# FFN block mask broadcast moved from TensorE to a DRAM round trip, and the first group's prologue reordered

A Trainium2 kernel in raw Bass, reviewed for correctness before it was run.

## The reference

~~~python
import numpy as np
import jax
import jax.numpy as jnp
def _softmax(x, axis=-1):
    return jax.nn.softmax(x, axis=axis)
def _gelu(x):
    return jax.nn.gelu(x, approximate=True)
def _silu(x):
    return jax.nn.silu(x)
def _sigmoid(x):
    return jax.nn.sigmoid(x)
def _layernorm(x, axis=-1, eps=1e-05):
    m = jnp.mean(x, axis=axis, keepdims=True)
    v = jnp.var(x, axis=axis, keepdims=True)
    return (x - m) / jnp.sqrt(v + eps)
def _scatter_add(tgt, idx, src, axis=0):
    return tgt.at[idx].add(src)
def _segment_sum(src, seg, n):
    return jax.ops.segment_sum(src, seg, n)
kernel_name = 'mk_adaln_attn_ffn_d1_seqx_r4_5d9666'
def setup_inputs(seed: int=0):
    np.random.seed(seed)
    _w = jnp.asarray
    def _rec_inputs():
        import jax
        import jax.numpy as jnp
        _rk = jax.random.key(seed)
        x = -7.109e-05 + 0.9999 * jax.random.normal(jax.random.fold_in(_rk, 1), (32, 64, 512), jnp.float32)
        _lenS = 64 - jax.random.randint(jax.random.fold_in(_rk, 7), (32,), 0, max(1, 64 // 4) + 1, jnp.int32)
        _lenS2 = 64 - jax.random.randint(jax.random.fold_in(_rk, 8), (32,), 0, max(1, 64 // 4) + 1, jnp.int32)
        itok_B_0_7 = jax.random.randint(jax.random.fold_in(_rk, 11), (32,), 0, 8, jnp.int32)
        itok_B_1_198 = jax.random.randint(jax.random.fold_in(_rk, 12), (32,), 1, 199, jnp.int32)
        return (x, itok_B_0_7, itok_B_1_198)
    x, itok_B_0_7, itok_B_1_198 = _rec_inputs()
    def _L0_cond_setup():
        import jax, jax.numpy as jnp
        import numpy as np
        B, C, D, T, N_SUBJECTS = (128, 64, 64, 512, 8)
        key = jax.random.key(seed)
        kx, ks, kw = jax.random.split(key, 3)
        x = jax.random.normal(kx, (B, C, T), dtype=jnp.float32)
        subjects = jax.random.randint(ks, (B,), 0, N_SUBJECTS, dtype=jnp.int64)
        weights = jax.random.normal(kw, (N_SUBJECTS, C, D), dtype=jnp.float32) * (1.0 / C ** 0.5)
        return {'x': x, 'subjects': subjects, 'weights': weights}
    _L0_cond_all = _L0_cond_setup()
    _L0_cond_in = {k: v for k, v in _L0_cond_all.items() if k in ('weights',)}
    del _L0_cond_all
    def _L0_attn_setup():
        import jax, jax.numpy as jnp
        import numpy as np
        H = 16
        KVH = 4
        D = 128
        HID = 512
        EPS = 1e-06
        GROUPS = H // KVH
        def elu_plus_one(x):
            return jax.nn.elu(x) + 1.0
        def _repeat_kv(x, b, s):
            x = x.reshape(b, s, KVH, 1, D)
            x = jnp.broadcast_to(x, (b, s, KVH, GROUPS, D))
            return x.reshape(b, s, H * D)
        def _split_heads(x, b, s, nh):
            return x.reshape(b, s, nh, D).transpose(0, 2, 1, 3)
        key = jax.random.key(seed)
        ks = jax.random.split(key, 8)
        s = 0.02
        return {'hidden_states': jax.random.normal(ks[0], (2, 1024, HID), jnp.float32), 'Wq': jax.random.normal(ks[1], (H * D, HID), jnp.float32) * s, 'bq': jnp.zeros((H * D,), jnp.float32), 'Wk': jax.random.normal(ks[2], (KVH * D, HID), jnp.float32) * s, 'bk': jnp.zeros((KVH * D,), jnp.float32), 'Wv': jax.random.normal(ks[3], (KVH * D, HID), jnp.float32) * s, 'bv': jnp.zeros((KVH * D,), jnp.float32), 'Wo': jax.random.normal(ks[4], (HID, H * D), jnp.float32) * s}
    _L0_attn_all = _L0_attn_setup()
    _L0_attn_in = {k: v for k, v in _L0_attn_all.items() if k in ('Wq', 'bq', 'Wk', 'bk', 'Wv', 'bv', 'Wo')}
    del _L0_attn_all
    def _L0_cond2_setup():
        import jax, jax.numpy as jnp
        import numpy as np
        B, C, T = (128, 64, 512)
        S, D = (200, 64)
        key = jax.random.key(seed)
        k1, k2, k3 = jax.random.split(key, 3)
        x = jax.random.normal(k1, (B, C, T), dtype=jnp.float32)
        conditions = jax.random.randint(k2, (B,), 0, S, dtype=jnp.int64)
        weights = jax.random.normal(k3, (S, C, D), dtype=jnp.float32) / jnp.sqrt(jnp.float32(C))
        return {'x': x, 'conditions': conditions, 'weights': weights}
    _L0_cond2_all = _L0_cond2_setup()
    _L0_cond2_in = {k: v for k, v in _L0_cond2_all.items() if k in ('weights',)}
    del _L0_cond2_all
    def _L0_ffn_setup():
        import jax, jax.numpy as jnp
        import numpy as np
        N_BLOCKS = 16
        BLOCK_SIZE = 128
        TOP_K = N_BLOCKS // 4
        key = jax.random.key(seed)
        k1, k2, k3, k4, k5 = jax.random.split(key, 5)
        in_f, out_f = (512, 2048)
        x = jax.random.normal(k1, (2, 1024, in_f), dtype=jnp.float32)
        Wr = jax.random.normal(k2, (N_BLOCKS, in_f), dtype=jnp.float32) * in_f ** (-0.5)
        br = jnp.zeros((N_BLOCKS,), dtype=jnp.float32)
        W1 = jax.random.normal(k3, (out_f, in_f), dtype=jnp.float32) * in_f ** (-0.5)
        W2 = jax.random.normal(k4, (in_f, out_f), dtype=jnp.float32) * out_f ** (-0.5)
        return {'x': x, 'Wr': Wr, 'br': br, 'W1': W1, 'W2': W2}
    _L0_ffn_all = _L0_ffn_setup()
    _L0_ffn_in = {k: v for k, v in _L0_ffn_all.items() if k in ('Wr', 'br', 'W1', 'W2')}
    del _L0_ffn_all
    return {'x': x, 'itok_B_0_7': itok_B_0_7, 'itok_B_1_198': itok_B_1_198, 'L0_cond_weights': _L0_cond_in['weights'], 'L0_attn_Wq': _L0_attn_in['Wq'], 'L0_attn_bq': _L0_attn_in['bq'], 'L0_attn_Wk': _L0_attn_in['Wk'], 'L0_attn_bk': _L0_attn_in['bk'], 'L0_attn_Wv': _L0_attn_in['Wv'], 'L0_attn_bv': _L0_attn_in['bv'], 'L0_attn_Wo': _L0_attn_in['Wo'], 'L0_cond2_weights': _L0_cond2_in['weights'], 'L0_ffn_Wr': _L0_ffn_in['Wr'], 'L0_ffn_br': _L0_ffn_in['br'], 'L0_ffn_W1': _L0_ffn_in['W1'], 'L0_ffn_W2': _L0_ffn_in['W2']}
def reference(x, itok_B_0_7, itok_B_1_198, L0_cond_weights, L0_attn_Wq, L0_attn_bq, L0_attn_Wk, L0_attn_bk, L0_attn_Wv, L0_attn_bv, L0_attn_Wo, L0_cond2_weights, L0_ffn_Wr, L0_ffn_br, L0_ffn_W1, L0_ffn_W2):
    import jax
    import jax.numpy as jnp
    def _L0_cond_ref(x, subjects, weights):
        import jax, jax.numpy as jnp
        import numpy as np
        B, C, D, T, N_SUBJECTS = (128, 64, 64, 512, 8)
        w = weights[subjects]
        out = jnp.einsum('bct,bcd->bdt', x, w)
        return out
    def _L0_attn_ref(hidden_states, Wq, bq, Wk, bk, Wv, bv, Wo):
        import jax, jax.numpy as jnp
        import numpy as np
        H = 16
        KVH = 4
        D = 128
        HID = 512
        EPS = 1e-06
        GROUPS = H // KVH
        def elu_plus_one(x):
            return jax.nn.elu(x) + 1.0
        def _repeat_kv(x, b, s):
            x = x.reshape(b, s, KVH, 1, D)
            x = jnp.broadcast_to(x, (b, s, KVH, GROUPS, D))
            return x.reshape(b, s, H * D)
        def _split_heads(x, b, s, nh):
            return x.reshape(b, s, nh, D).transpose(0, 2, 1, 3)
        b, s, _ = hidden_states.shape
        q = hidden_states @ Wq.T + bq
        k = hidden_states @ Wk.T + bk
        v = hidden_states @ Wv.T + bv
        k = _repeat_kv(k, b, s)
        v = _repeat_kv(v, b, s)
        q = _split_heads(q, b, s, H)
        k = _split_heads(k, b, s, H)
        v = _split_heads(v, b, s, H)
        sq = elu_plus_one(q)
        sk = elu_plus_one(k)
        kv = jnp.einsum('bhsd,bhse->bhde', sk, v)
        qkv = jnp.einsum('bhsd,bhde->bhse', sq, kv)
        k_sum = sk.sum(axis=2)
        norm = jnp.einsum('bhsd,bhd->bhs', sq, k_sum)
        attn = qkv / (norm[..., None] + EPS)
        attn = attn.transpose(0, 2, 1, 3).reshape(b, s, H * D)
        return attn @ Wo.T
    def _L0_cond2_ref(x, conditions, weights):
        import jax, jax.numpy as jnp
        import numpy as np
        B, C, T = (128, 64, 512)
        S, D = (200, 64)
        w = weights[conditions]
        return jnp.einsum('bct,bcd->bdt', x, w)
    def _L0_ffn_ref(x, Wr, br, W1, W2):
        import jax, jax.numpy as jnp
        import numpy as np
        N_BLOCKS = 16
        BLOCK_SIZE = 128
        TOP_K = N_BLOCKS // 4
        x_shape = x.shape
        in_f = x_shape[-1]
        xf = x.reshape(-1, in_f)
        n = xf.shape[0]
        prob = jax.nn.softmax(xf @ Wr.T + br, axis=-1)
        _, idx = jax.lax.top_k(prob, TOP_K)
        mask = jnp.zeros((n, N_BLOCKS), dtype=xf.dtype)
        mask = mask.at[jnp.arange(n)[:, None], idx].set(1.0)
        W1b = W1.reshape(N_BLOCKS, BLOCK_SIZE, in_f)
        h = jnp.einsum('nf,ibf->nib', xf, W1b)
        h = jax.nn.gelu(h, approximate=False) * mask[:, :, None]
        W2b = W2.reshape(in_f, N_BLOCKS, BLOCK_SIZE)
        y = jnp.einsum('nib,fib->nf', h, W2b)
        return y.reshape(x_shape)
    x = x + _L0_attn_ref(_L0_cond_ref(x, itok_B_0_7, L0_cond_weights), L0_attn_Wq, L0_attn_bq, L0_attn_Wk, L0_attn_bk, L0_attn_Wv, L0_attn_bv, L0_attn_Wo)
    x = x + _L0_ffn_ref(_L0_cond2_ref(x, itok_B_1_198, L0_cond2_weights), L0_ffn_Wr, L0_ffn_br, L0_ffn_W1, L0_ffn_W2)
    return x
_drawn_inputs = setup_inputs
def setup_inputs(seed=0):
    import zlib
    import numpy as np
    out = dict(_drawn_inputs(seed))
    spreads = {'L0_attn_bq': (0.0, 0.8),
     'L0_attn_bk': (0.0, 0.8),
     'L0_attn_bv': (0.0, 0.1),
     'L0_ffn_br': (0.0, 0.1)}
    factors = {'L0_attn_Wq': 5.856, 'L0_attn_Wk': 4.969}
    for name, (base, spread) in spreads.items():
        noise = np.random.default_rng([zlib.crc32(name.encode()), seed]).standard_normal(out[name].shape)
        drawn = base * np.exp(spread * noise) if base else spread * noise
        out[name] = jnp.asarray(drawn.astype(out[name].dtype))
    for name, factor in factors.items():
        out[name] = (out[name] * factor).astype(out[name].dtype)
    return out
~~~

## The kernel before

This version passed the check below.

Parts that the change does not touch are left out, as marked.

~~~python
import concourse.bass as bass
from concourse import mybir
from contextlib import ExitStack
F32 = mybir.dt.float32
F16 = mybir.dt.float16
I32 = mybir.dt.int32
U32 = mybir.dt.uint32
ALU = mybir.AluOpType
ACT = mybir.ActivationFunctionType
AX = mybir.AxisListType
B, C, T = 32, 64, 512
H, KVH, D = 16, 4, 128
GQ = H // KVH
NB, TOPK = 16, 4
KC = T // 128
GB = 8
NG = B // GB
TOK = GB * C
NP = GB // 2
DV = D + 1
WS = 32.0
AS = 16.0
EPS = 1e-6
UNDERFLOW = -104.0
SP_, SQ_, SA_, SF_ = NP, H + NP, KVH * NP, NP + 6 * NP
A_CR = 8
def adaln_attn_ffn(nc, x_d, i1_d, i2_d, cw_d, cw2_d, wq_d, wk_d, wv_d, wo_d, bq_d, bk_d, bv_d,
                   wr_d, br_d, w1_d, w2_d, x1_d, out_d):
    ctx = ExitStack()
    with ctx:
        def sb(name, shape, dt):
            return ctx.enter_context(nc.sbuf_tensor(name, shape, dt))
        def pb(name):
            return ctx.enter_context(nc.psum_tensor(name, [128, 512], F32))
        def sem(name):
            return ctx.enter_context(nc.semaphore(name))
        wa = sb("wa", [128, 2, KC, H * D], F16)
        wb = sb("wb", [128, 2, H, T], F16)
        wk = sb("wk", [128, 2, KC, KVH * D], F16)
        wv = sb("wv", [128, 2, KC, KVH * D], F16)
        wr = sb("wr", [128, 2, KC, NB], F16)
        wr32 = sb("wr32", [128, KC, NB], F32)
        bq = sb("bq", [128, H], F32)
        bq1 = sb("bq1", [128, H], F32)
        bk1 = sb("bk1", [128, KVH * D], F32)
        bv = sb("bv", [128, KVH * D], F32)
        brb = sb("brb", [128, NB], F32)
        negone = sb("negone", [128, 1], F32)
        zero = sb("zero", [128, 1], F32)
        idx = sb("idx", [1, 2, B], I32)
        ident = sb("ident", [128, 128], F32)
        iota = sb("iota", [128, NB], F32)
        stage = sb("stage", [128, 2, 512], F32)
        xin = sb("xin", [128, 2, T], F32)
        xs = sb("xs", [128, 2, 2, T], F16)
        cw = sb("cw", [128, 2, 128], F32)
        cws = sb("cws", [128, 2, 2, 128], F16)
# ... lines 58 to 60 left out
        kf, vf = kvf[:, 0, :], kvf[:, 1, :]
        sk = sb("sk", [128, 2, 2, KVH * D], F16)
        vs = sb("vs", [128, 2, 2, KVH, DV], F16)
        kv = sb("kv", [128, 2, GB, KVH, DV], F16)
        e = sb("e", [128, 2, TOK], F32)
        u = sb("u", [128, 2, TOK], F32)
        sq = sb("sq", [128, 2, 2, GB, GQ, C], F16)
        att = sb("att", [128, 2, 4, 128], F32)
        den = sb("den", [128, 4], F32)
        rden = sb("rden", [128, 4], F32)
        mid = sb("mid", [128, 2, H, TOK], F16)
        xres = sb("xres", [128, 2, T], F32)
        w2s = (kv[:].rearrange("p a b j d -> p (a b j d)")[:, 0:H * T].rearrange("p (h t) -> p h t", h=H),
               sq[:].rearrange("p s a b h c -> p (s a b h c)").rearrange("p (h t) -> p h t", h=H))
        stages = (stage, kvf, e, u)
        wstage = mid[:].rearrange("p a h t -> p (a h t)").bitcast(F32).rearrange("p (c n) -> p c n", n=512)
        lg = sb("lg", [128, NP, NB], F32)
        mx = sb("mx", [128, NP], F32)
        top = sb("top", [128, NP, 8], F32)
        topi = sb("topi", [128, NP, 8], U32)
        topf = sb("topf", [128, NP, 8], F32)
        eq = ku[:, 0:NP * TOPK * NB].rearrange("p (a k n) -> p a k n", a=NP, k=TOPK)
        mask = sb("mask", [128, NP, NB], F32)
        pad = sb("pad", [128, 1], F32)
        maskT = sb("maskT", [NB, TOK], F16)
        sel = sb("sel", [NB, NB, 128], F16)
        Q = [pb(f"Q{i}") for i in range(2)]
        F = [pb(f"F{i}") for i in range(2)]
        M = ctx.enter_context(nc.psum_tensor("M", [128, 2, 512], F32))
        TR = [pb(f"TR{i}") for i in range(2)]
        idx_in = [sem(f"idx_in{i}") for i in range(2)]
        bias_in = sem("bias_in")
        consts_in = sem("consts_in")
        pool_consts = sem("pool_consts")
        dve_consts = sem("dve_consts")
        act_consts = sem("act_consts")
        w_in = [sem(f"w_in{i}") for i in range(4)]
        w_hi = sem("w_hi")
# ... lines 99 to 119 left out
        q_free = [sem(f"q_free{i}") for i in range(2)]
        e_ready = sem("e_ready")
        e_hi = sem("e_hi")
        e_free = sem("e_free")
        heads_free = sem("heads_free")
        m_free = sem("m_free")
        t_free = sem("t_free")
        mid_hi = sem("mid_hi")
        tr_free = sem("tr_free")
        o_free = sem("o_free")
        res_in = [sem(f"res_in{i}") for i in range(2)]
        stored = [sem(f"stored{i}") for i in range(2)]
        routed = sem("routed")
        lg_read = sem("lg_read")
        dve_own = sem("dve_own")
        masked = sem("masked")
        maskT_ps = sem("maskT_ps")
        maskT_sb = sem("maskT_sb")
        spread = sem("spread")
        CONDS = [("cond", p, 0) for p in range(NP)]
        KVS = [("kv", p, n) for p in range(NP) for n in range(4)]
        PROJ = [(w, p, 0) for p in range(NP) for w in ("k", "v")]
        STEADY = CONDS + PROJ[:4] + KVS[:4] + PROJ[4:6] + KVS[4:8] + PROJ[6:8] + KVS[8:]
        FIRST = CONDS[:2] + PROJ[:2] + CONDS[2:] + STEADY[6:]
        def bank(order, use):
            kind, p, n = use
            if kind == "kv" and order is FIRST:
                return (M[:, 0, :], M[:, 1, :], TR[0], TR[1])[n], 2 + n
            i = {"cond": p % 2, "k": 0, "v": 1, "kv": n % 2}[kind]
            return F[i], i
        def read(order, kind, p, n=0):
            return order.index((kind, p, n)) + 1
        def bank_read(order, kind, p, n=0):
            at = order.index((kind, p, n))
            same = [i for i in range(at) if bank(order, order[i])[1] == bank(order, order[at])[1]]
            return same[-1] + 1 if same else None
        UNITS = [(w, k, 0) for w in range(2) for k in range(0, KC, 2)]
        UNITS += [(2, k, j) for j in range(KVH) for k in range(0, KC, 2)] + [(3, h, 0) for h in range(0, H, 2)]
        W_Q, W_O, W_ALL = 4, 12, 20
        S_1, S_ALL = 8, 16
        def unit_at(v, part):
            w, rows, cols = UNITS[v]
            if w == 3:
                return wb[:, part, rows:rows + 2, :]
            return (wk, wv, wa)[w][:, part, rows:rows + 2, cols * 512:(cols + 1) * 512]
        def late_unit_at(v, part):
            if v < S_1:
                return wa[:, part, 2 * (v % 2):2 * (v % 2) + 2, v // 2 * 512:(v // 2 + 1) * 512]
            return w2s[part][:, 2 * (v - S_1):2 * (v - S_1) + 2, :]
        PASSES = ((0, 0), (0, 1), (1, 0))
        block = ctx.enter_context(nc.Block())
        @block.sync
        def _(sp):
# ... lines 173 to 175 left out
            def load_x(g, p, layer):
# ... lines 177 to 184 left out
                if isinstance(g, int) and g == 0 and p == 0:
                    sp.wait_ge(idx_in[0], 16)
                    sp.wait_ge(pool_consts, 1)
                for h in range(2):
                    i = sp.value_load(idx[0:1, layer, bass.ds(t + h, 1)], min_val=0, max_val=n - 1)
# ... lines 190 to 229 left out
            for n, (b_sb, b_d) in enumerate(((bk1, bk_d), (bv, bv_d))):
                sp.dma_start(b_sb[:], b_d.rearrange("(a n) -> a n", a=1).to_broadcast([128, 512])).then_inc(bias_in, 16)
                load_x(0, 2 + n, 0)
            sp.dma_start(bq[:], bq_d).then_inc(consts_in, 16)
            sp.dma_start(brb[:], br_d.rearrange("(a n) -> a n", a=1).to_broadcast([128, NB])).then_inc(consts_in, 16)
            sp.dma_start(wr32[:], wr_d.rearrange("(k p) n -> p k n", p=128)).then_inc(consts_in, 16)
            for q in range(2, 10):
                load_weights(q)
            sp.dma_start(idx[0:1, 1, :], i2_d.rearrange("(a n) -> a n", a=1)).then_inc(idx_in[1], 16)
            sp.wait_ge(idx_in[1], 16)
            with sp.Fori(0, NG - 1) as g:
                body(g, 0, 0)
            body(NG - 1, 0, 1)
            with sp.Fori(NG, 2 * NG - 1) as g:
                body(g, 1, 1)
            body(2 * NG - 1, 1, None)
            for q in stored:
                sp.wait_ge(q, 16 * (4 * NG + 1))
        @block.gpsimd
        def _(pool):
            pool.memset(cw[:], 0.0).then_inc(pool_consts, 1)
            pool.memset(ident[:], 0.0).then_inc(pool_consts, 1)
            pool.memset(sel[:], 0.0).then_inc(pool_consts, 1)
            pool.iota(iota[:], pattern=[[1, NB]], base=0, channel_multiplier=0,
                      allow_small_or_imprecise_dtypes=True).then_inc(pool_consts, 1)
            pool.wait_ge(pool_consts, 4)
            pool.affine_select(out=ident[:], in_=ident[:], compare_op=ALU.not_equal, fill=1.0, base=0,
                               pattern=[[-1, 128]], channel_multiplier=1).then_inc(pool_consts, 1)
            pool.affine_select(out=sel[:], in_=sel[:], compare_op=ALU.not_equal, fill=1.0, base=0,
                               pattern=[[-1, NB], [0, 128]], channel_multiplier=1).then_inc(pool_consts, 1)
            def x_split(g, p):
                s = p % 2
                pool.wait_ge(x_hi, g * NP + p + 1)
                pool.tensor_tensor(xs[:, s, 1, :], xin[:, s, :], xs[:, s, 0, :], ALU.subtract)
                pool.tensor_tensor(cws[:, s, 1, :], cw[:, s, :], cws[:, s, 0, :], ALU.subtract).then_inc(x_lo, 1)
            def kv_split(g, p):
                s = p % 2
                pool.wait_ge(sk_hi, g * NP + p + 1)
                pool.tensor_tensor(sk[:, s, 1, :], kf, sk[:, s, 0, :], ALU.subtract).then_inc(sk_lo, 1)
                pool.wait_ge(vs_hi, g * NP + p + 1)
                pool.tensor_tensor(vs[:, s, 1, :, 0:D], vf.rearrange("p (h d) -> p h d", h=KVH),
                                   vs[:, s, 0, :, 0:D], ALU.subtract).then_inc(vs_lo, 1)
            x_split(0, 0)
# ... lines 273 to 275 left out
            for p in range(NP):
                kv_split(0, p)
            with pool.Fori(0, NG - 1) as g:
                for p in range(NP):
                    x_split(g + 1, p)
                for p in range(NP):
                    kv_split(g + 1, p)
            for p in range(NP):
                x_split(NG, p)
            with pool.Fori(NG, 2 * NG - 1) as g:
                for p in range(NP):
                    x_split(g + 1, p)
        @block.scalar
        def _(act):
# ... lines 290 to 295 left out
            def x_high(g, p):
# ... lines 297 to 301 left out
                nc.scalar.activation(cws[:, s, 0, :], cw[:, s, :], ACT.Copy).then_inc(x_hi, 1)
            def cond_high(g, p):
                act.wait_ge(cond_done, g * NP + p + 1)
                if not (isinstance(g, int) and g == 0):
# ... lines 306 to 324 left out
            def kvprod_high(g, p, order=STEADY):
                for n in range(4):
                    jj, b = n // 2, n % 2
                    act.wait_ge(kv_done, 4 * (g * NP + p) + n + 1)
                    act.wait_ge(heads_free, SA_ * g + A_CR)
                    nc.scalar.activation(kv[:, 0, 2 * p + b, 2 * jj:2 * jj + 2, :],
                                         bank(order, ("kv", p, n))[0][:, 0:2 * DV].rearrange("p (j d) -> p j d", j=2), ACT.Copy).then_inc(kv_hi, 1)
# ... lines 332 to 338 left out
            def q_high(g, h):
                act.wait_ge(e_ready, H * g + h + 1)
                act.wait_ge(heads_free, SA_ * g + 4 * (h // GQ) - 4 + A_CR)
                nc.scalar.activation(sq[:, (h // GQ) % 2, 0, :, h % GQ, :],
                                     e[:, h % 2, :].rearrange("p (b s) -> p b s", b=GB), ACT.Copy).then_inc(e_hi, 1)
            def mid_high(g, n):
                j, i = n // NP, n % NP
                act.wait_ge(t_free, SA_ * g + n + 3)
                act.wait_ge(o_free, NP * g + 1)
                for b in range(2):
# ... lines 349 to 352 left out
            def fetch(v):
# ... lines 354 to 363 left out
                act.dma_start(stages[v % 4][:], w_d[rows * 128:(rows + 2) * 128, cols * 512:(cols + 1) * 512]
                              .rearrange("(k p) n -> p k n", p=128)).then_inc(st_in[v % 4], 16)
            def late_high(v0, v1):
                for v in range(v0, v1):
                    if v:
# ... lines 369 to 372 left out
                    if v == S_1:
                        act.wait_ge(heads_free, SA_ * NG + A_CR)
                    nc.scalar.activation(late_unit_at(v, 0), stages[v % 4][:], ACT.Copy, scale=WS).then_inc(st_hi, 1)
            def body_a(g, nxt, f):
# ... lines 377 to 421 left out
                        v_high(g + 1, p, f)
                        kvprod_high(g + 1, p - 1)
                    kvprod_high(g + 1, 3)
                else:
                    late_high(2, 3)
                    mid_high(g, 13)
                    late_high(3, 4)
                    mid_high(g, 14)
                    late_high(4, 6)
                    mid_high(g, 15)
                    late_high(6, 11)
                    mask_high(g + 1)
                    late_high(11, S_ALL)
                    act.wait_ge(st_lo, S_ALL)
            def mask_high(g):
                act.wait_ge(maskT_ps, g - NG + 1)
                if not (isinstance(g, int) and g == NG):
                    act.wait_ge(spread, NB * (g - NG))
                nc.scalar.activation(maskT[:], M[0:NB, 1, :], ACT.Copy).then_inc(maskT_sb, 1)
            def gelu_read(g, h):
                s = h % 2
                act.wait_ge(q_done, H * g + h + 1)
                act.wait_ge(e_free, H * g + h + 1)
                nc.scalar.activation(e[:, s, :], Q[s][:], ACT.Gelu, bias=zero[:], scale=1.0 / WS).then_inc(q_free[s], 1)
            def gelu_high(g, h):
                act.wait_ge(e_ready, H * g + h + 1)
                act.wait_ge(o_free, NP * g + 1)
                nc.scalar.activation(mid[:, 0, h, :], e[:, h % 2, :], ACT.Copy).then_inc(e_hi, 1)
            def body_b(g, more):
                for h in range(H):
                    gelu_read(g, h)
                    if h:
                        gelu_high(g, h - 1)
                    if more and h in (8, 9):
                        x_high(g + 1, h - 8)
                    if more and h in (14, 15):
                        x_high(g + 1, h - 12)
                gelu_high(g, H - 1)
                if more:
                    for p in range(NP):
                        cond_high(g + 1, p)
                    mask_high(g + 1)
            def weight_high(v0, v1):
                for v in range(v0, v1):
                    act.wait_ge(w_in[v // 2 % 4], 16 * (v // 8 + 1))
                    c = 2 * v % 16
                    nc.scalar.activation(unit_at(v, 0), wstage[:, c:c + 2, :], ACT.Copy, scale=WS).then_inc(w_hi, 1)
            weight_high(0, 1)
            x_high(0, 0)
            x_high(0, 1)
            weight_high(1, 2)
            cond_high(0, 0)
            cond_high(0, 1)
            weight_high(2, 4)
            x_high(0, 2)
            x_high(0, 3)
            k_expo(0, 0, 0, FIRST)
            k_high(0, 0)
            v_high(0, 0, 0, FIRST)
            cond_high(0, 2)
            cond_high(0, 3)
            constants()
            for p in range(1, NP):
                v = 5 * p - 1
                weight_high(v, v + 1)
                k_expo(0, p, 0, FIRST)
                weight_high(v + 1, v + 2)
                k_high(0, p)
                if p < 3:
                    weight_high(v + 2, v + 3)
                v_high(0, p, 0, FIRST)
                kvprod_high(0, p - 1, FIRST)
                if p < 3:
                    weight_high(v + 3, v + 5)
            kvprod_high(0, 3, FIRST)
            weight_high(16, W_ALL)
            with act.Fori(0, NG - 1) as g:
                body_a(g, 0, (g + 1) * SF_)
            body_a(NG - 1, 1, SF_ * NG)
            with act.Fori(NG, 2 * NG - 1) as g:
                body_b(g, True)
            body_b(2 * NG - 1, False)
        @block.vector
        def _(dve):
            own = [0]
            def step(ins):
                own[0] += 1
                ins.then_inc(dve_own, 1)
# ... lines 510 to 512 left out
            dve.sem_inc(m_free, 1)
            dve.sem_inc(tr_free, 2)
            nc.vector.memset(negone[:], -1.0).then_inc(dve_consts, 1)
            nc.vector.memset(zero[:], 0.0).then_inc(dve_consts, 1)
# ... lines 517 to 531 left out
            def k_bias(g, p):
                dve.wait_ge(k_done, g * NP + p + 1)
                nc.vector.scalar_tensor_tensor(out=ku[:], in0=F[0][:], scalar=1.0 / WS, in1=bk1[:],
                                               op0=ALU.mult, op1=ALU.add).then_inc(f_read, 1)
            def v_bias(g, p):
                dve.wait_ge(v_done, g * NP + p + 1)
                if not (isinstance(g, int) and g == 0 and p == 0):
                    dve.wait_ge(vs_lo, g * NP + p)
                nc.vector.scalar_tensor_tensor(out=vf, in0=F[1][:], scalar=1.0 / WS, in1=bv[:],
                                               op0=ALU.mult, op1=ALU.add).then_inc(f_read, 1)
            def k_max(g, p):
                dve.wait_ge(k_exp, g * NP + p + 1)
# ... lines 544 to 552 left out
            def q_max(g, h):
                s = h % 2
                dve.wait_ge(q_free[s], (SQ_ // 2) * g + h // 2 + 2)
                nc.vector.scalar_tensor_tensor(out=e[:, s, :], in0=e[:, s, :], scalar=1.0, in1=u[:, s, :],
                                               op0=ALU.min, op1=ALU.max).then_inc(e_ready, 1)
            def q_low(g, h):
                dve.wait_ge(e_hi, H * g + h + 1)
# ... lines 560 to 562 left out
            def normalise(g, n, at):
                dve.wait_ge(heads_free, SA_ * g + n + 1 + A_CR)
                den_ps = M[:, :, D:2 * DV:DV]
                nc.vector.tensor_scalar(den[:].rearrange("p (a b) -> p a b", a=2), den_ps, EPS, 1.0 / AS,
                                        ALU.add, ALU.mult).then_inc(dve_own, 1)
                dve.wait_ge(dve_own, at + 2 * n + 1)
                nc.vector.reciprocal(rden[:], den[:]).then_inc(dve_own, 1)
                dve.wait_ge(dve_own, at + 2 * n + 2)
                dve.wait_ge(t_free, SA_ * g + n + 1)
                nc.vector.tensor_tensor(att[:, n % 2, :, :].rearrange("p (a b) d -> p a b d", a=2),
                                        M[:, :, 0:2 * DV].rearrange("p a (b d) -> p a b d", b=2)[:, :, :, 0:D],
                                        rden[:].rearrange("p (a b) -> p a b", a=2).unsqueeze(3).to_broadcast([128, 2, 2, D]),
                                        ALU.mult).then_inc(m_free, 1)
            def mid_low(g, n):
                j, i = n // NP, n % NP
                dve.wait_ge(mid_hi, SA_ * g + n + 1)
                for b in range(2):
                    at = (slice(GQ * j, GQ * j + GQ), slice((2 * i + b) * C, (2 * i + b + 1) * C))
                    last = nc.vector.tensor_tensor(mid[:, 1, at[0], at[1]],
                                                   TR[n % 2][:, b * 256:(b + 1) * 256].rearrange("p (h s) -> p h s", h=GQ),
                                                   mid[:, 0, at[0], at[1]], ALU.subtract)
                last.then_inc(tr_free, 1)
            def add_res(g, p, scale):
                s = p % 2
                dve.wait_ge(o_free, NP * g + p + 2)
                dve.wait_ge(res_in[s], 16 * (2 * g + p // 2 + 1))
                nc.vector.scalar_tensor_tensor(out=xres[:, s, :], in0=Q[s][:], scalar=scale, in1=xres[:, s, :],
                                               op0=ALU.mult, op1=ALU.add).then_inc(q_free[s], 1)
            def body_a(g, nxt):
                at = 2 * SA_ * g
# ... lines 593 to 658 left out
            def late_low(v0, v1):
                for v in range(v0, v1):
                    dve.wait_ge(st_hi, v + 1)
                    nc.vector.scalar_tensor_tensor(out=late_unit_at(v, 1), in0=stages[v % 4][:], scalar=WS,
                                                   in1=late_unit_at(v, 0), op0=ALU.mult, op1=ALU.subtract).then_inc(st_lo, 1)
            R_OWN = 3 + 2 * NP + 2
            def route(g, at):
                dve.wait_ge(routed, g - NG + 1)
                nc.vector.scalar_tensor_tensor(out=lg[:], in0=M[:, 0, 0:NP * NB].rearrange("p (a n) -> p a n", a=NP),
                                               scalar=1.0, in1=brb[:].unsqueeze(1).to_broadcast([128, NP, NB]),
                                               op0=ALU.mult, op1=ALU.add).then_inc(lg_read, 1)
                dve.wait_ge(lg_read, g - NG + 1)
                nc.vector.tensor_reduce(mx[:], lg[:], AX.X, ALU.max).then_inc(dve_own, 1)
                dve.wait_ge(dve_own, at + 1)
                nc.vector.tensor_tensor(lg[:], lg[:], mx[:].unsqueeze(2).to_broadcast([128, NP, NB]), ALU.subtract)\
                    .then_inc(dve_own, 1)
                dve.wait_ge(dve_own, at + 2)
# ... lines 676 to 684 left out
                dve.wait_ge(dve_own, at + 3 + 2 * NP)
                nc.vector.tensor_copy(topf[:], topi[:]).then_inc(dve_own, 1)
                dve.wait_ge(dve_own, at + 4 + 2 * NP)
                for p in range(NP):
                    last = nc.vector.tensor_tensor(eq[:, p, :, :], topf[:, p, 0:TOPK].unsqueeze(2).to_broadcast([128, TOPK, NB]),
                                                   iota[:].unsqueeze(1).to_broadcast([128, TOPK, NB]), ALU.is_equal)
                last.then_inc(dve_own, 1)
                dve.wait_ge(dve_own, at + 5 + 2 * NP)
                nc.vector.tensor_reduce(mask[:], eq.rearrange("p a k n -> p a n k"), AX.X, ALU.add).then_inc(masked, 1)
            def gelu_mask(g, h):
                s = h % 2
                dve.wait_ge(q_free[s], (SQ_ // 2) * g + h // 2 + 2)
                dve.wait_ge(spread, NB * (g - NG) + h + 1)
                nc.vector.tensor_tensor(e[:, s, :], e[:, s, :], TR[s][:], ALU.mult).then_inc(e_ready, 1)
            def gelu_low(g, h):
                dve.wait_ge(e_hi, H * g + h + 1)
                nc.vector.tensor_tensor(mid[:, 1, h, :], e[:, h % 2, :], mid[:, 0, h, :], ALU.subtract).then_inc(e_free, 1)
            def body_b(g, more):
                for h in range(H):
                    gelu_mask(g, h)
                    if h:
                        gelu_low(g, h - 1)
                gelu_low(g, H - 1)
                if more:
                    for p in range(NP):
                        cond_low(g + 1, p)
                for p in range(NP):
                    add_res(g, p, 1.0 / WS)
                    if more and p == 0:
                        route(g + 1, 2 * SA_ * NG + R_OWN * (g + 1 - NG))
            def weight_low(v0, v1):
                for v in range(v0, v1):
                    dve.wait_ge(w_hi, v + 1)
                    c = 2 * v % 16
                    nc.vector.scalar_tensor_tensor(out=unit_at(v, 1), in0=wstage[:, c:c + 2, :], scalar=WS,
                                                   in1=unit_at(v, 0), op0=ALU.mult, op1=ALU.subtract).then_inc(w_lo, 1)
            weight_low(0, 2)
            cond_low(0, 0)
            cond_low(0, 1)
            bias_one()
            weight_low(2, 4)
            k_bias(0, 0)
            k_max(0, 0)
            v_bias(0, 0)
            cond_low(0, 2)
            cond_low(0, 3)
            router_low()
            for p in range(1, NP):
                v = 5 * p - 1
                k_bias(0, p)
                weight_low(v, v + 1)
                k_max(0, p)
                weight_low(v + 1, v + 2)
                v_bias(0, p)
                if p < 3:
                    weight_low(v + 2, v + 3)
                kvprod_low(0, p - 1, FIRST)
                if p < 3:
                    weight_low(v + 3, v + 5)
            kvprod_low(0, 3, FIRST)
            weight_low(16, W_ALL)
            with dve.Fori(0, NG - 1) as g:
                body_a(g, 0)
            body_a(NG - 1, 1)
            with dve.Fori(NG, 2 * NG - 1) as g:
                body_b(g, True)
            body_b(2 * NG - 1, False)
        @block.tensor
        def _(pe):
            pe.sem_inc(heads_free, A_CR)
            pe.sem_inc(t_free, 2)
            pe.sem_inc(o_free, 1)
            def product(out, lhs, rhs, k, n):
                for q, (a, b) in enumerate(PASSES):
                    last = nc.tensor.matmul(out, lhs(a), rhs(b), start=(k == 0 and q == 0),
                                            stop=(k == n - 1 and q == len(PASSES) - 1))
                return last
            def cond(g, p, f, order=STEADY):
                s = p % 2
                pe.wait_ge(x_lo, g * NP + p + 1)
                if order is STEADY:
                    pe.wait_ge(f_read, f + p - 1)
                elif p >= 2:
                    pe.wait_ge(f_read, bank_read(order, "cond", p))
                for k in range(KC):
                    last = product(F[s][:, k * 128:(k + 1) * 128], lambda a: xs[:, s, a, k * 128:(k + 1) * 128],
                                   lambda b: cws[:, s, b, :], 0, 1)
                last.then_inc(cond_done, 1)
            def project(g, p, n, f, order=STEADY):
                pe.wait_ge(f_read, f + max(read(order, "cond", p), bank_read(order, "kv"[n], p)))
                for k in range(KC):
                    last = product(F[n][:], lambda a: hT[:, a, k, p * 128:(p + 1) * 128],
# ... lines 777 to 792 left out
            def wide(g, h, w1=False):
                pe.wait_ge(q_free[h % 2], (SQ_ // 2) * g + h // 2 + 1)
                if h % 4 == 0:
                    if w1:
                        pe.wait_ge(st_lo, h // 2 + 2)
                    else:
                        pe.wait_ge(w_lo, W_Q + h // 2 + 2)
                for k in range(KC):
                    last = product(Q[h % 2][:], lambda a: wa[:, a, k, h * D:(h + 1) * D], lambda b: hT[:, b, k, :], k, KC)
                last.then_inc(q_done, 1)
            def heads(g, n):
                j, i = n // NP, n % NP
                pe.wait_ge(e_free, H * g + GQ * j + GQ - 1 + 3)
                pe.wait_ge(m_free, SA_ * g + n + 1)
                for b in range(2):
                    for t in range(2):
# ... lines 809 to 812 left out
            def turn(g, n):
                pe.wait_ge(m_free, SA_ * g + n + 2)
                pe.wait_ge(tr_free, SA_ * g + n + 1)
                for t in range(4):
                    last = nc.tensor.transpose(TR[n % 2][:, t * 128:(t + 1) * 128], att[:, n % 2, t, :], ident[:])
                last.then_inc(t_free, 1)
            def output(g, p, c, w2=False):
                if c == 0:
                    pe.wait_ge(q_free[p % 2], (SQ_ // 2) * g + H // 2 + p // 2 + 1)
                if not w2:
                    pe.wait_ge(w_lo, W_O + 2 * (c + 1))
                    pe.wait_ge(tr_free, SA_ * g + NP * c + p + 3)
                elif p == 0:
                    pe.wait_ge(st_lo, S_1 + 2 * (c + 1))
# ... lines 827 to 832 left out
            def router(g):
                if not (isinstance(g, int) and g == NG):
                    pe.wait_ge(lg_read, g - NG)
                else:
                    pe.wait_ge(m_free, SA_ * NG + 1)
                for p in range(NP):
                    for k in range(KC):
                        last = product(M[:, 0, p * NB:(p + 1) * NB], lambda a: hT[:, a, k, p * 128:(p + 1) * 128],
                                       lambda b: wr[:, b, k, :], k, KC)
                last.then_inc(routed, 1)
            def turn_mask(g):
                pe.wait_ge(masked, g - NG + 1)
                if not (isinstance(g, int) and g == NG):
                    pe.wait_ge(maskT_sb, g - NG)
                for p in range(NP):
                    last = nc.tensor.transpose(M[0:NB, 1, p * 128:(p + 1) * 128], mask[:, p, :], ident[:])
                last.then_inc(maskT_ps, 1)
            def spread_mask(g, h):
                if h == 0:
                    pe.wait_ge(maskT_sb, g - NG + 1)
                    pe.wait_ge(tr_free, SA_ * NG + 2)
                pe.wait_ge(e_ready, H * g + h - 1)
                nc.tensor.matmul(TR[h % 2][:], sel[:, h, :], maskT[:], start=True, stop=True).then_inc(spread, 1)
            def body_a(g, nxt, f):
                for h in range(H):
                    wide(g, h)
                    if h == 5:
                        pe.wait_ge(f_read, f)
                    if h >= 5:
                        heads(g, h - 5)
                    if h >= 6:
                        turn(g, h - 6)
                    if h in (13, 14):
                        cond(g + 1, h - 13, f)
                output(g, 0, 0)
                heads(g, 11)
                turn(g, 10)
                output(g, 0, 1)
                cond(g + 1, 2, f)
                heads(g, 12)
                turn(g, 11)
                output(g, 0, 2)
                cond(g + 1, 3, f)
                heads(g, 13)
                turn(g, 12)
                if nxt == 0:
# ... lines 879 to 888 left out
                    for p in range(NP):
# ... lines 890 to 892 left out
                        for n in range(4):
                            kv_product(g + 1, p, n, f)
                            if p < 3 and (p, n) != (2, 3):
                                output(g, p + 1, n)
                            if (p, n) == (3, 0):
# ... lines 898 to 907 left out
                    turn(g, 15)
                    output(g, 1, 3)
                    pe.wait_ge(f_read, f + NP)
                    router(g + 1)
                    for p in (2, 3):
                        for c in range(4):
                            output(g, p, c)
                        if p == 2:
                            turn_mask(g + 1)
            def body_b(g, more, f):
                for h in range(H):
                    wide(g, h, w1=True)
                    spread_mask(g, h)
                    if more and h in (13, 14):
                        cond(g + 1, h - 13, f)
                for p in range(NP):
                    for c in range(4):
                        output(g, p, c, w2=True)
                        if more and p == 0 and c < 2:
                            cond(g + 1, 2 + c, f)
                    if more and p == 0:
                        pe.wait_ge(f_read, f + NP)
                        router(g + 1)
                    if more and p == 1:
                        turn_mask(g + 1)
            cond(0, 0, 0, FIRST)
            cond(0, 1, 0, FIRST)
            pe.wait_ge(w_lo, 2)
            project(0, 0, 0, 0, FIRST)
            pe.wait_ge(w_lo, W_Q)
            project(0, 0, 1, 0, FIRST)
            cond(0, 2, 0, FIRST)
            cond(0, 3, 0, FIRST)
            pe.wait_ge(pool_consts, 6)
            pe.wait_ge(dve_consts, 5)
            for p in range(NP):
                if p + 1 < NP:
                    project(0, p + 1, 0, 0, FIRST)
                    project(0, p + 1, 1, 0, FIRST)
                for n in range(4):
                    kv_product(0, p, n, 0, FIRST)
            with pe.Fori(0, NG - 1) as g:
                body_a(g, 0, (g + 1) * SF_)
            body_a(NG - 1, 1, SF_ * NG)
            with pe.Fori(NG, 2 * NG - 1) as g:
                body_b(g, True, SF_ * NG + NP * (g + 1 - NG))
            body_b(2 * NG - 1, False, None)
_SHAPE = (B, C, T)
def kernel(**inputs):
    import numpy as _np
    import concourse.bacc as _bacc
    from concourse import mybir as _mybir
    from concourse.bass_utils import run_bass_kernel_spmd as _run
    nc = _bacc.Bacc("TRN2", target_bir_lowering=False, num_devices=1)
    arr = {k: _np.asarray(v) for k, v in inputs.items()}
    laid = {
        "x": arr["x"], "i1": arr["itok_B_0_7"], "i2": arr["itok_B_1_198"],
        "cw": arr["L0_cond_weights"], "cw2": arr["L0_cond2_weights"],
        "wq": arr["L0_attn_Wq"].T, "wk": arr["L0_attn_Wk"].T, "wv": arr["L0_attn_Wv"].T, "wo": arr["L0_attn_Wo"].T,
        "bq": arr["L0_attn_bq"].reshape(H, D).T, "bk": arr["L0_attn_bk"], "bv": arr["L0_attn_bv"],
        "wr": arr["L0_ffn_Wr"].T, "br": arr["L0_ffn_br"], "w1": arr["L0_ffn_W1"].T, "w2": arr["L0_ffn_W2"].T,
    }
    arrays, args = {}, []
    for name, a in laid.items():
        a = _np.ascontiguousarray(a)
        arrays[f"in_{name}_dram"] = a
        args.append(nc.dram_tensor(f"in_{name}_dram", a.shape, _mybir.dt.from_np(a.dtype), kind="ExternalInput").ap())
    args.append(nc.dram_tensor("x1_dram", _SHAPE, _mybir.dt.float32, kind="Internal").ap())
    args.append(nc.dram_tensor("out_0_dram", _SHAPE, _mybir.dt.float32, kind="ExternalOutput").ap())
    adaln_attn_ffn(nc, *args)
    r = _run(nc, [arrays], core_ids=[0])
    return r.results[0]["out_0_dram"]
~~~

## The change

The per-block mask of the FFN phase no longer goes through sixteen selector matmuls per group into PSUM. ScalarE stores the transposed mask `maskT` to a small DRAM tensor. Four broadcast DMAs then bring it back onto all 128 partitions, into the space of `wk` and `wv`, whose weights are no longer needed, so VectorE multiplies from SBUF. The prologue interleaves weight splitting with the first group's projections in a new order, so that the conditioning products and the V bias need not wait behind the K activation. In the FFN phase, two conditioning products move one output chunk later.

~~~diff
--- before.py
+++ after.py
@@ -24,9 +24,9 @@
 UNDERFLOW = -104.0
 SP_, SQ_, SA_, SF_ = NP, H + NP, KVH * NP, NP + 6 * NP
 A_CR = 8
 def adaln_attn_ffn(nc, x_d, i1_d, i2_d, cw_d, cw2_d, wq_d, wk_d, wv_d, wo_d, bq_d, bk_d, bv_d,
-                   wr_d, br_d, w1_d, w2_d, x1_d, out_d):
+                   wr_d, br_d, w1_d, w2_d, x1_d, mask_d, out_d):
     ctx = ExitStack()
     with ctx:
         def sb(name, shape, dt):
             return ctx.enter_context(nc.sbuf_tensor(name, shape, dt))
@@ -82,9 +82,9 @@
         eq = ku[:, 0:NP * TOPK * NB].rearrange("p (a k n) -> p a k n", a=NP, k=TOPK)
         mask = sb("mask", [128, NP, NB], F32)
         pad = sb("pad", [128, 1], F32)
         maskT = sb("maskT", [NB, TOK], F16)
-        sel = sb("sel", [NB, NB, 128], F16)
+        maskb = tuple(w[:].rearrange("p a k n -> p (a k) n") for w in (wk, wv))
         Q = [pb(f"Q{i}") for i in range(2)]
         F = [pb(f"F{i}") for i in range(2)]
         M = ctx.enter_context(nc.psum_tensor("M", [128, 2, 512], F32))
         TR = [pb(f"TR{i}") for i in range(2)]
@@ -134,9 +134,10 @@
         dve_own = sem("dve_own")
         masked = sem("masked")
         maskT_ps = sem("maskT_ps")
         maskT_sb = sem("maskT_sb")
-        spread = sem("spread")
+        mask_out = sem("mask_out")
+        mask_in = [sem(f"mask_in{i}") for i in range(4)]
         CONDS = [("cond", p, 0) for p in range(NP)]
         KVS = [("kv", p, n) for p in range(NP) for n in range(4)]
         PROJ = [(w, p, 0) for p in range(NP) for w in ("k", "v")]
         STEADY = CONDS + PROJ[:4] + KVS[:4] + PROJ[4:6] + KVS[4:8] + PROJ[6:8] + KVS[8:]
@@ -248,16 +249,13 @@
         @block.gpsimd
         def _(pool):
             pool.memset(cw[:], 0.0).then_inc(pool_consts, 1)
             pool.memset(ident[:], 0.0).then_inc(pool_consts, 1)
-            pool.memset(sel[:], 0.0).then_inc(pool_consts, 1)
             pool.iota(iota[:], pattern=[[1, NB]], base=0, channel_multiplier=0,
                       allow_small_or_imprecise_dtypes=True).then_inc(pool_consts, 1)
-            pool.wait_ge(pool_consts, 4)
+            pool.wait_ge(pool_consts, 3)
             pool.affine_select(out=ident[:], in_=ident[:], compare_op=ALU.not_equal, fill=1.0, base=0,
                                pattern=[[-1, 128]], channel_multiplier=1).then_inc(pool_consts, 1)
-            pool.affine_select(out=sel[:], in_=sel[:], compare_op=ALU.not_equal, fill=1.0, base=0,
-                               pattern=[[-1, NB], [0, 128]], channel_multiplier=1).then_inc(pool_consts, 1)
             def x_split(g, p):
                 s = p % 2
                 pool.wait_ge(x_hi, g * NP + p + 1)
                 pool.tensor_tensor(xs[:, s, 1, :], xin[:, s, :], xs[:, s, 0, :], ALU.subtract)
@@ -430,15 +428,26 @@
                     late_high(4, 6)
                     mid_high(g, 15)
                     late_high(6, 11)
                     mask_high(g + 1)
-                    late_high(11, S_ALL)
+                    late_high(11, 14)
+                    mask_broadcast(g + 1)
+                    late_high(14, S_ALL)
                     act.wait_ge(st_lo, S_ALL)
             def mask_high(g):
                 act.wait_ge(maskT_ps, g - NG + 1)
                 if not (isinstance(g, int) and g == NG):
-                    act.wait_ge(spread, NB * (g - NG))
+                    act.wait_ge(mask_out, 16 * (g - NG))
                 nc.scalar.activation(maskT[:], M[0:NB, 1, :], ACT.Copy).then_inc(maskT_sb, 1)
+                act.wait_ge(maskT_sb, g - NG + 1)
+                act.wait_ge(e_ready, H * g)
+                act.dma_start(mask_d, maskT[:]).then_inc(mask_out, 16)
+            def mask_broadcast(g):
+                act.wait_ge(mask_out, 16 * (g - NG + 1))
+                for q in range(4):
+                    act.dma_start(maskb[q // 2][:, q % 2 * 4:q % 2 * 4 + 4, :].rearrange("p n t -> p (n t)"),
+                                  mask_d[4 * q:4 * q + 4, :].rearrange("(a n) t -> a (n t)", a=1)
+                                  .to_broadcast([128, 4 * TOK])).then_inc(mask_in[q], 16)
             def gelu_read(g, h):
                 s = h % 2
                 act.wait_ge(q_done, H * g + h + 1)
                 act.wait_ge(e_free, H * g + h + 1)
@@ -460,8 +469,9 @@
                 if more:
                     for p in range(NP):
                         cond_high(g + 1, p)
                     mask_high(g + 1)
+                    mask_broadcast(g + 1)
             def weight_high(v0, v1):
                 for v in range(v0, v1):
                     act.wait_ge(w_in[v // 2 % 4], 16 * (v // 8 + 1))
                     c = 2 * v % 16
@@ -475,27 +485,27 @@
             weight_high(2, 4)
             x_high(0, 2)
             x_high(0, 3)
             k_expo(0, 0, 0, FIRST)
+            cond_high(0, 2)
+            cond_high(0, 3)
             k_high(0, 0)
             v_high(0, 0, 0, FIRST)
-            cond_high(0, 2)
-            cond_high(0, 3)
             constants()
             for p in range(1, NP):
-                v = 5 * p - 1
-                weight_high(v, v + 1)
+                v = W_Q + 4 * (p - 1)
+                weight_high(v, v + 2)
                 k_expo(0, p, 0, FIRST)
-                weight_high(v + 1, v + 2)
+                if p < 3:
+                    weight_high(v + 2, v + 3)
                 k_high(0, p)
                 if p < 3:
-                    weight_high(v + 2, v + 3)
+                    weight_high(v + 3, v + 4)
                 v_high(0, p, 0, FIRST)
                 kvprod_high(0, p - 1, FIRST)
-                if p < 3:
-                    weight_high(v + 3, v + 5)
+            weight_high(14, 17)
             kvprod_high(0, 3, FIRST)
-            weight_high(16, W_ALL)
+            weight_high(17, W_ALL)
             with act.Fori(0, NG - 1) as g:
                 body_a(g, 0, (g + 1) * SF_)
             body_a(NG - 1, 1, SF_ * NG)
             with act.Fori(NG, 2 * NG - 1) as g:
@@ -693,10 +703,11 @@
                 nc.vector.tensor_reduce(mask[:], eq.rearrange("p a k n -> p a n k"), AX.X, ALU.add).then_inc(masked, 1)
             def gelu_mask(g, h):
                 s = h % 2
                 dve.wait_ge(q_free[s], (SQ_ // 2) * g + h // 2 + 2)
-                dve.wait_ge(spread, NB * (g - NG) + h + 1)
-                nc.vector.tensor_tensor(e[:, s, :], e[:, s, :], TR[s][:], ALU.mult).then_inc(e_ready, 1)
+                if h % 4 == 0:
+                    dve.wait_ge(mask_in[h // 4], 16 * (g - NG + 1))
+                nc.vector.tensor_tensor(e[:, s, :], e[:, s, :], maskb[h // 8][:, h % 8, :], ALU.mult).then_inc(e_ready, 1)
             def gelu_low(g, h):
                 dve.wait_ge(e_hi, H * g + h + 1)
                 nc.vector.tensor_tensor(mid[:, 1, h, :], e[:, h % 2, :], mid[:, 0, h, :], ALU.subtract).then_inc(e_free, 1)
             def body_b(g, more):
@@ -723,27 +734,30 @@
             cond_low(0, 1)
             bias_one()
             weight_low(2, 4)
             k_bias(0, 0)
+            v_bias(0, 0)
             k_max(0, 0)
-            v_bias(0, 0)
             cond_low(0, 2)
             cond_low(0, 3)
             router_low()
             for p in range(1, NP):
-                v = 5 * p - 1
+                v = W_Q + 4 * (p - 1)
+                if p == 1:
+                    weight_low(v, v + 2)
                 k_bias(0, p)
-                weight_low(v, v + 1)
+                if p > 1:
+                    weight_low(v, v + 2)
                 k_max(0, p)
-                weight_low(v + 1, v + 2)
+                if p < 3:
+                    weight_low(v + 2, v + 3)
                 v_bias(0, p)
                 if p < 3:
-                    weight_low(v + 2, v + 3)
+                    weight_low(v + 3, v + 4)
                 kvprod_low(0, p - 1, FIRST)
-                if p < 3:
-                    weight_low(v + 3, v + 5)
+            weight_low(14, 17)
             kvprod_low(0, 3, FIRST)
-            weight_low(16, W_ALL)
+            weight_low(17, W_ALL)
             with dve.Fori(0, NG - 1) as g:
                 body_a(g, 0)
             body_a(NG - 1, 1)
             with dve.Fori(NG, 2 * NG - 1) as g:
@@ -846,14 +860,8 @@
                     pe.wait_ge(maskT_sb, g - NG)
                 for p in range(NP):
                     last = nc.tensor.transpose(M[0:NB, 1, p * 128:(p + 1) * 128], mask[:, p, :], ident[:])
                 last.then_inc(maskT_ps, 1)
-            def spread_mask(g, h):
-                if h == 0:
-                    pe.wait_ge(maskT_sb, g - NG + 1)
-                    pe.wait_ge(tr_free, SA_ * NG + 2)
-                pe.wait_ge(e_ready, H * g + h - 1)
-                nc.tensor.matmul(TR[h % 2][:], sel[:, h, :], maskT[:], start=True, stop=True).then_inc(spread, 1)
             def body_a(g, nxt, f):
                 for h in range(H):
                     wide(g, h)
                     if h == 5:
@@ -916,16 +924,15 @@
                             turn_mask(g + 1)
             def body_b(g, more, f):
                 for h in range(H):
                     wide(g, h, w1=True)
-                    spread_mask(g, h)
                     if more and h in (13, 14):
                         cond(g + 1, h - 13, f)
                 for p in range(NP):
                     for c in range(4):
                         output(g, p, c, w2=True)
-                        if more and p == 0 and c < 2:
-                            cond(g + 1, 2 + c, f)
+                        if more and p == 0 and c in (1, 2):
+                            cond(g + 1, 1 + c, f)
                     if more and p == 0:
                         pe.wait_ge(f_read, f + NP)
                         router(g + 1)
                     if more and p == 1:
@@ -937,9 +944,9 @@
             pe.wait_ge(w_lo, W_Q)
             project(0, 0, 1, 0, FIRST)
             cond(0, 2, 0, FIRST)
             cond(0, 3, 0, FIRST)
-            pe.wait_ge(pool_consts, 6)
+            pe.wait_ge(pool_consts, 4)
             pe.wait_ge(dve_consts, 5)
             for p in range(NP):
                 if p + 1 < NP:
                     project(0, p + 1, 0, 0, FIRST)
@@ -972,8 +979,9 @@
         a = _np.ascontiguousarray(a)
         arrays[f"in_{name}_dram"] = a
         args.append(nc.dram_tensor(f"in_{name}_dram", a.shape, _mybir.dt.from_np(a.dtype), kind="ExternalInput").ap())
     args.append(nc.dram_tensor("x1_dram", _SHAPE, _mybir.dt.float32, kind="Internal").ap())
+    args.append(nc.dram_tensor("mask_dram", (NB, TOK), _mybir.dt.float16, kind="Internal").ap())
     args.append(nc.dram_tensor("out_0_dram", _SHAPE, _mybir.dt.float32, kind="ExternalOutput").ap())
     adaln_attn_ffn(nc, *args)
     r = _run(nc, [arrays], core_ids=[0])
     return r.results[0]["out_0_dram"]
~~~

## The check

The check is the build for the chip, then a run in the instruction-level simulator with its race detector on. The run must end, and the outputs must be finite and agree with the reference within bounds. The ways it can end:

A. it passes
B. a data race: two accesses to the same memory (SBUF, PSUM or DRAM) that nothing orders, a PSUM bank conflict among them
C. a semaphore race: a wait that different increments can meet, or an increment or clear that is not ordered with a wait and can change what the wait sees
D. deadlock or hang: instructions wait on each other for ever, whether the build finds the cycle, the simulator stops, or the run times out
E. NaN or inf turns up in an output or on the way
F. wrong values: finite, but they differ from the reference by more than the check allows
G. a read of memory that was never written or still holds another tile's data, or an access out of bounds
H. the build refuses the kernel: no space, an operand or instruction that the hardware rules do not allow, or a check of the builder such as low-precision accumulation
I. the chip stops the program with an error

## The review, before the run

**Reuse of `wk`/`wv` as `maskb`.** The last readers are the `project` matmuls of group NG-1, run inside `body_a(NG-2)`. VectorE waits on `k_done`/`v_done` for them. The chain then runs through `masked`, `turn_mask`, `maskT_ps` and ScalarE's `mask_high`, and only then to the broadcast DMAs. `body_a(NG-1, 1)` projects no further group. Safe.

**Rewriting `maskb` each group.** `mask_high(g+1)` waits `act.wait_ge(e_ready, H * g)` with g+1, that is 16(g+1). `q_max` and `gelu_mask` each add 16 per group, so this value means `gelu_mask(g, 15)` has finished reading. At NG the wait is 64, already reached in the attention phase. Safe.

**`mask_d` in DRAM.**
- Read after write: `act.wait_ge(mask_out, 16 * (g - NG + 1))` precedes the loads.
- Write after read: `gelu_mask` at h = 0, 4, 8, 12 waits for all four `mask_in`. `e_ready` then reaches ScalarE before the next store.

**`maskT`.** The copy waits for the earlier store on `mask_out`. The store waits for the copy's own `maskT_sb`, so ScalarE order alone is not trusted. Safe.

**Semaphore values.** `mask_out` and each `mask_in[q]` have one DMA in flight, and each wait is a full multiple of 16. The Trainium skill's DMA page says only the full count proves that the data landed. No wait can be met by another transfer's increments.

**Indices.** For h = 4q+n, the DMA writes `maskb[q//2]` at row 4(q%2)+n. The reader uses `maskb[h//8][:, h%8, :]`, the same place. `wk` viewed as [128, 8, 512] fits TOK = 512. The source rows merge into a contiguous [1, 2048], broadcast the same way as the bias loads. F32 times F16 in SBUF, both from partition 0, is legal.

**Lost waits on TensorE.** `spread_mask` held TensorE to `e_ready` and `tr_free`. TR has no other user in the FFN phase, and `wide` is still gated by `q_free`. `output` with `w2=True` must wait on `e_free` in lines not shown. Block 15's `gelu_low` was never implied by `spread_mask`, so that wait must be explicit. This is the place that deserves the least trust.

**`mask` overwritten by the next `route`.** It follows `routed`, which follows the earlier transposes on TensorE. Safe.

**Constants.** Pool now does three increments, then one `affine_select`, making four. The waits were changed to 3 and 4. The `cw` memset is still first, so SP's wait for 1 holds.

**Prologue, `f_read` order.** FIRST is c0, c1, k0, v0, c2, c3, k1, v1, and so on. VectorE still increments in that order, because `k_max` does not increment `f_read`. `cond(0,2)` needs 3 (`k_bias`). `cond(0,3)` needs 4 (`v_bias`), which now runs before `k_max` and needs only TensorE. ScalarE's earlier `cond_high(0,2)` and `cond_high(0,3)` therefore cannot close a cycle. `k_max` needs only `k_expo`, which precedes them.

**Weight units.** Both engines cover 4–7, 8–11, 12–13, 14–16 and 17–19, once each and in order. At p=1 `weight_low(4, 6)` precedes `k_bias`, and ScalarE issues `weight_high(4, 6)` before `k_expo` waits on that bias. For p>1 `k_bias` comes first and needs no new weight. Eight staging slots recycle in order: the last load needs units 10 and 11, which finish at p=2. No deadlock.

**Moved `cond` in `body_b`.** c = 1, 2 gives p = 2, 3. The waits f+1 and f+2 are met by `cond_low(g+1, 0)` and `cond_low(g+1, 1)`, which depend on no output. The router still waits f+NP.

**Split `late_high`.** 11–13 then 14–15, with only a DMA wait between. The stage buffers are untouched by the mask.

**Numerics.** The mask is 0 or 1 and exact in F16, so results should be unchanged.

Chances: A 87%, B 4%, C 2%, D 3%, E 0.5%, F 1%, G 0.5%, H 1.5%, I 0.5%.

Forecast: A

## The result

The version passed the check.

## Why

The pass settles that no access race, stuck wait or wrong value showed under the simulator and its race detector. Why each place holds is read from the code. The slips named below are not run.

**The masks take over `wk` and `wv`.** The first broadcast follows `maskT_ps`, raised by `turn_mask(NG)` on TensorE, after the last projections in TensorE's order. That product also depends on `route(NG)`, after VectorE has waited on the last `k_done` and `v_done`.

**Overwriting the masks each group.** ScalarE waits `act.wait_ge(e_ready, H * g)`. For group g+1 this is 16(g+1), the count after `gelu_mask(g, 15)`. In `body_b` the line is a second guard: `gelu_high(g, H - 1)` already waits `H * g + h + 1` with h = 15, the same number, earlier on ScalarE. The new mask also comes only after `route(g + 1)`, which stands behind `gelu_low(g, H - 1)` in VectorE's order, and that waits for `gelu_high(g, H - 1)`. A broadcast placed before that `gelu_high` call would therefore wait for ever on `mask_out`, not overwrite blocks still being read.

**`maskT` and `mask_d`.** `act.wait_ge(maskT_sb, g - NG + 1)` holds the store until the copy into `maskT` is complete. Without it the DMA could read `maskT` while the copy is in flight. `act.wait_ge(mask_out, 16 * (g - NG + 1))` puts the loads after the store. The next copy into `maskT` waits for `16 * (g - NG)` with its own, larger g, so the previous store has left.

**Four semaphores for four loads.** `mask_in[q]` has one DMA in flight and VectorE waits for `16 * (g - NG + 1)`. One shared semaphore with waits at 16, 32, 48 and 64 would have mixed the partial increments of four transfers, and 16 would not have shown that blocks 0–3 had landed.

**Indices.** Block h = 4q + n is written at `maskb[q // 2]`, row `q % 2 * 4` + n, and read at `maskb[h // 8][:, h % 8, :]`. For h = 13, q is 3 and n is 1: tensor 1, row 5, on both sides.

**Constants.** Pool now gives three increments, waits for 3, and gives a fourth. TensorE waits for 4. Leaving 6 there would have stopped TensorE for ever.

**Prologue.** `cond(0, 2)` and `cond(0, 3)` need `f_read` 3 and 4, from `k_bias(0, 0)` and `v_bias(0, 0)`. In ScalarE's order `k_expo(0, 0, 0, FIRST)` stands before `cond_high(0, 2)`, and in VectorE's order `v_bias(0, 0)` now stands before `k_max(0, 0)`. Had `cond_high(0, 3)` stood before `k_expo`, with `v_bias` behind `k_max`, a cycle would close. ScalarE would wait for `cond(0, 3)`, that for `v_bias`, `v_bias` would stand behind `k_max`, and `k_max` would wait for `k_expo`.

**Weight units.** Both engines split units 4–7, 8–11, 12–13, 14–16 and 17–19. That makes 20 with the first four, which is `W_ALL`.

**Not settled.** The waits of `output` on `e_free`, the slot waits of the weight loads and any further `pool_consts` waits stand in lines left out. The pass speaks for them but does not show them. Nothing printed gives times, so the gain is open.

## On a chip

The pass says nothing of speed: `gelu_mask` now reads two SBUF tensors, and by the Trainium skill's page on SBUF such an instruction contends with a GpSimd operation that reads SBUF, as `x_split` does. The order of the DRAM round trip rests on full completion counts in the code; no chip run is shown.

## The review in hindsight

The forecast of A was right. The deciding step was to take each new memory path as a pair of hazards and close both directions with a number: `mask_out` before the loads, and `e_ready` at 16(g+1) before the next overwrite. The same care went to the prologue, where the review worked out that `cond(0,2)` needs `f_read` 3 and `cond(0,3)` needs 4, and saw that `k_expo` still precedes both `cond_high` calls.

One point could be sharper. The review rests the rewriting of `maskb` on the new wait `act.wait_ge(e_ready, H * g)` alone, yet `gelu_high(g, H - 1)` has already waited for the same value on ScalarE in `body_b`. That makes the new wait a second guard there.

The claim that "`k_max` does not increment `f_read`" lies in lines left out, but could have been backed from the constants: `SF_` is NP + 6·NP = 28, which is 4 conditioning products, 8 projections and 16 key-value products, with nothing left for `k_max`. The place named as least trusted, the `e_free` wait in `output`, was a fair choice, since its lines are not printed.

## What to carry to other kernels

When data moves from an on-chip product to a store and reload, write out both hazards at every stop: the source buffer, the DRAM tensor and the destination. Give each DMA that may be in flight and is waited for by itself its own semaphore, since only the full count shows that its data has landed. When a producer is deleted, lower every wait that counted it and ask what else its waits had ordered. When independent instructions swap places on several engines, redo the wait chain across all of them, because one engine's order can be safe only while another's is.
